# A change to a kernel

A Trainium2 kernel in raw Bass. Each change is traced through the code before it is run; then its result is given, and at the end why.

## The kernel

This version passes the check below. Parts that the changes do not touch are left out, as marked.

~~~python
from contextlib import ExitStack
import math
import concourse.bass as bass
from concourse import mybir
ALU = mybir.AluOpType
ACT = mybir.ActivationFunctionType
AX = mybir.AxisListType
F32 = mybir.dt.float32
F16 = mybir.dt.float16
BF16 = mybir.dt.bfloat16
U8 = mybir.dt.uint8
P = 128
EPS = 1e-5
ARENA = 25 * 1024
WK_EPS = 1e-9
K_CAP = 60.0
SP_CAP = 30.0
XS = 2.0 ** 11
W0S = 2.0 ** -4
W1S = 2.0 ** -9
FS = 4.0 * 2.0 ** 2
ZS = 2.0 ** -21
SEM_NAMES = """
x_loaded wq_loaded wr_loaded k0_loaded mix_loaded scal_loaded wa_loaded wk_loaded wb_loaded ident_ready const_ready rank_clear signs_ready chan_ready chain mix_ready w1_ready signs_used k0_joined const_done
square_turned square_ready absmax_ready absmax_turned absmax_diag absmax_spread absmax_all scales_ready prep_turned prep_high prep_out prep_sbuf
bn_done
a_stat a_vareps a_rstd a_centred a_xn a_xnT a_prev a_xh a_xm a_xl a_k a_v a_r a_ek a_ekm a_kv a_scanK a_scanV
# ... lines 28 to 33 left out
def build(nc, A, out):
    B, T, C = A["L0_attn_x"].shape
    SEQ = 512 // T
    N = SEQ * T
    J = N // P
    G = B * T // N
    F = A["L0_ffn_k0"].shape[1]
    FC = F // P
    POOLED = 2
    DI = A["L1_attn_W_in"].shape[1] // 2
    IC = DI // P
    DS = A["L1_attn_W_dt"].shape[0]
    TAPS = A["L1_attn_conv_w"].shape[2]
    NR, E, _ = A["L1_ffn_routed_up"].shape
    NS = A["L1_ffn_shared_up"].shape[0]
    TOP_K = 4
    UC = (NS + NR) * E // P
    RC = NR * E // P
    assert G % 2 == 0
    GP = 3
    GV = RC - GP
    I_IN, I_UP, I_RW, I_WX, I_DT, I_CW, I_CB = range(7)
    NSC = 7
    XC_S, C_FAC, B_FAC, D_FAC = range(4)
    x_d = A["L0_attn_x"].rearrange("b t c -> (b t) c").rearrange("(g p j) c -> g p (j c)", p=P, j=J)
    out_d = out.rearrange("b t c -> (b t) c").rearrange("(g p j) c -> g p (j c)", p=P, j=J)
    with ExitStack() as ctx:
        def sb(name, shape, dt=F32):
            return ctx.enter_context(nc.sbuf_tensor(name, shape, dt))
        sem = {n: ctx.enter_context(nc.semaphore(n)) for n in SEM_NAMES}
        bank = [ctx.enter_context(nc.psum_tensor(f"bank{i}", [P, 512], F32)) for i in range(8)]
        x_all = sb("x_all", [P, G * N])
        ident = sb("ident", [P, P])
        ones = sb("ones", [P, P])
        neghalf = sb("neghalf", [P, J])
        epsc = sb("epsc", [P, J])
        wsq = sb("wsq", [P, 4, P])
        k0_u = sb("k0_u", [P, 2, F], U8)
        k1_u = sb("k1_u", [P, FC, F], U8)
        k2_u = sb("k2_u", [P, FC, P], U8)
        scal = sb("scal", [P, 3])
        chan = sb("chan", [P, 3])
        w_in = sb("w_in", [P, 2 * DI])
        cw = sb("cw", [P, IC, TAPS])
        cb = sb("cb", [P, IC])
        bdt = sb("bdt", [P, IC])
        wx = sb("wx", [P, IC, 2 * DS + DI])
        wdt = sb("wdt", [P, DI])
        w_out = sb("w_out", [P, IC, P])
        up_n = sb("up_n", [P, UC, P])
        dn_n = sb("dn_n", [P, UC, P])
        rw_n = sb("rw_n", [NR, P])
        wsqT = sb("wsqT", [P, 4, P])
        w0 = sb("w0", [P, F], F16)
        w0d = sb("w0d", [P, F])
        w1 = sb("w1", [P, FC, F], F16)
        w2 = sb("w2", [P, FC, P], F16)
        sg_ = sb("sg_", [P, 2])
        sab = sb("sab", [P, 2])
        w0c = sb("w0c", [P, 1])
        w1c = sb("w1c", [P, 2])
        c3 = sb("c3", [P, 4])
        tch = sb("tch", [P, 4])
        dec = sb("dec", [P, T])
        upH = sb("upH", [P, UC * P], F16)
        upL = sb("upL", [P, UC * P], F16)
        rwH = sb("rwH", [P, NR], F16)
        rwL = sb("rwL", [P, NR], F16)
        w_inH = sb("w_inH", [P, 2 * DI], F16)
        w_inL = sb("w_inL", [P, 2 * DI], F16)
        amax = sb("amax", [P, NSC])
        amx = sb("amx", [P, 1])
        adiag = sb("adiag", [P, NSC])
        pow2 = sb("pow2", [P, NSC])
        wsc = sb("wsc", [P, NSC])
        inv = sb("inv", [P, NSC])
        xinv = sb("xinv", [P, 3])
        bnd = sb("bnd", [P, 2])
        fac = sb("fac", [P, 4])
        cws = sb("cws", [P, IC, TAPS])
        dnT = sb("dnT", [P, UC * P])
        wcH = sb("wcH", [P, IC, DI], F16)
        wcL = sb("wcL", [P, IC, DI], F16)
        wbs = sb("wbs", [P, IC])
        s1 = sb("s1", [P, IC, DS + 1])
        s1W = sb("s1W", [P, IC, P], F16)
        s2W = sb("s2W", [P, DI], F16)
        s2B = sb("s2B", [P, P], F16)
        st = sb("st", [P, J, 6])
        mv = sb("mv", [P, J, 2])
        ve = sb("ve", [P, J])
        rstd = sb("rstd", [P, J])
        xn = sb("xn", [P, J, P])
        xh = sb("xh", [P, N], F16)
        xl = sb("xl", [P, N], F16)
        xh_ = sb("xh_", [P, N], F16)
        xl_ = sb("xl_", [P, N], F16)
        thf = sb("thf", [P, N])
        gp = sb("gp", [P, N])
        sg = sb("sg", [P, N])
        prev = sb("prev", [P, SEQ, T])
        Pk = sb("Pk", [P, SEQ, T + 1])
        Pv = sb("Pv", [P, SEQ, T + 1])
        pe_ = sb("pe_", [P, J, NR + TOP_K])
        arena = sb("arena", [P, ARENA])
        used = {0: 0, 1: 0}
        def tile(layer, shape, dt=F32):
            size = math.prod(shape[1:]) * (2 if dt in (F16, BF16) else 4) // 4
            flat = arena[0:shape[0], used[layer]:used[layer] + size]
            used[layer] += size
            flat = flat if dt == F32 else flat.bitcast(dt)
            names = "abcd"[:len(shape) - 1]
            if len(names) == 1:
                return flat
            return flat.rearrange(f"p ({' '.join(names)}) -> p {' '.join(names)}", **dict(zip(names, shape[1:])))
        xm = tile(0, [P, N])
        ek = tile(0, [P, N])
# ... lines 151 to 177 left out
        gate = tile(1, [P, N])
        act = tile(1, [P, UC, N])
        prod = tile(1, [P, RC, N])
        xdt = tile(1, [P, IC, N])
# ... lines 182 to 186 left out
        H = tile(1, [P, IC, N])
# ... lines 188 to 202 left out
        loads_b = [
            (w_in[:, :], A["L1_attn_W_in"]),
            (cw[:, :, :], A["L1_attn_conv_w"].rearrange("(k p) a t -> p k (a t)", p=P)),
            (cb[:, :], A["L1_attn_conv_b"].rearrange("(k p) -> p k", p=P)),
            (bdt[:, :], A["L1_attn_b_dt"].rearrange("(k p) -> p k", p=P)),
            (wx[:, :, :], A["L1_attn_W_x"].rearrange("(k p) m -> p k m", p=P)),
            *((wdt[r + 1:r + 1 + DS, :], A["L1_attn_W_dt"]) for r in range(0, P, 32)),
            (w_out[:, :, :], A["L1_attn_W_out"].rearrange("(k p) m -> p k m", p=P)),
            (up_n[:, 0, :], A["L1_ffn_shared_up"].rearrange("s e h -> (s e) h")),
            (up_n[:, 1:UC, :], A["L1_ffn_routed_up"].rearrange("r e h -> (r e) h").rearrange("(p k) h -> p k h", k=RC)),
            (dn_n[:, 0, :].rearrange("h (s e) -> h s e", e=E), A["L1_ffn_shared_down"].rearrange("s h e -> h s e")),
            (dn_n[:, 1:UC, :].rearrange("h k (r e) -> h (k r) e", e=E),
             A["L1_ffn_routed_down"].rearrange("r h e -> h r e")),
            (rw_n[:, :], A["L1_ffn_router_w"]),
        ]
        WQ_ALL, WR_ALL, WS_ALL, WA_ALL, WK_ALL, WB_ALL = (
# ... lines 219 to 225 left out
        UB, NB = len(up_b), len(up_b) + len(dn_b)
# ... lines 227 to 233 left out
        def after(eng, semaphore, value):
            if not (isinstance(value, int) and value <= 0):
                eng.wait_ge(semaphore, value)
        def has(n):
            return not isinstance(n, int) or 0 <= n < G
        def at_most(n):
            return min(n, G) if isinstance(n, int) else n
        def bodies(eng, body, between={}):
            def peeled(n):
                body(n)
                if n in between:
                    between[n]()
            for n in range(3):
                peeled(n)
            with eng.Fori(3, G - 1) as n:
                body(n)
            for n in range(G - 1, G + 2):
                peeled(n)
        def paired(eng, body):
            for n in range(3):
                body(n, n % 2)
            with eng.Fori(0, (G - 4) // 2) as i:
                body(2 * i + 3, 1)
                body(2 * i + 4, 0)
            for n in range(G - 1, G + 2):
                body(n, n % 2)
        TAP_ORDER = ((0, 0), (0, 1), (1, 0), (0, 2), (1, 1), (1, 2))
        CONV_AT = {kt: i + 1 for i, kt in enumerate(TAP_ORDER)}
        CONV_DONE = [CONV_AT[k, TAPS - 2] for k in range(IC)]
        def xs_of(n):
            return x_all[:, bass.ds(n * N, N)]
        def seqs(ap):
            return ap.rearrange("p (s t) -> p s t", s=SEQ)
        @block.sync
        def _(sp):
# ... lines 269 to 277 left out
            for dst, src in loads_b:
                sp.dma_start(dst, src, allow_slow_non_contiguous=dst.shape[1] == IC).then_inc(sem["wb_loaded"], 16)
            with sp.Fori(2, G) as n:
                sp.wait_ge(sem["x_loaded"], n * 16)
                sp.dma_start(xs_of(n), x_d[bass.ds(n, 1)].rearrange("g p f -> (g p) f")).then_inc(sem["x_loaded"], 16)
            def store(n):
                sp.wait_ge(sem["b_out"], n + 1)
                dst = out_d[n] if isinstance(n, int) else out_d[bass.ds(n, 1)].rearrange("g p f -> (g p) f")
                sp.dma_start(dst, xs_of(n)).then_inc(sem["stored"], 16)
# ... lines 287 to 292 left out
        def _(pool):
            g = nc.gpsimd
            for dst, src in loads_k:
                pool.dma_start(dst, src).then_inc(sem["wk_loaded"], 16)
            g.memset(ident[:, :], 0.0).then_inc(sem["const_ready"], 1)
            pool.wait_ge(sem["const_ready"], 1)
            g.affine_select(out=ident[:, :], in_=ident[:, :], compare_op=ALU.not_equal, fill=1.0, base=0,
                            pattern=[[-1, P]], channel_multiplier=1).then_inc(sem["ident_ready"], 1)
            g.memset(epsc[:, :], EPS).then_inc(sem["const_ready"], 1)
            g.memset(neghalf[:, :], -0.5).then_inc(sem["const_ready"], 1)
            pool.wait_ge(sem["const_ready"], 3)
            def spread_of_rows(n, ph):
                pool.wait_ge(sem[ph + "stat"], n + 1)
                g.tensor_tensor(ve[:, :], mv[:, :, 1], epsc[:, :], ALU.add).then_inc(sem[ph + "vareps"], 1)
                pool.wait_ge(sem[ph + "vareps"], n + 1)
                g.tensor_tensor(rstd[:, :], ve[:, :], neghalf[:, :], ALU.pow).then_inc(sem[ph + "rstd"], 1)
            def normalise_step(n, ph, step):
                if step == 0:
                    spread_of_rows(n, ph)
                elif step == 1:
                    after(pool, sem[ph + "xnT"], n)
                    g.tensor_tensor(xn[:, :, :], xs_of(n).rearrange("p (j c) -> p j c", j=J),
                                    mv[:, :, 0:1].to_broadcast([P, J, P]), ALU.subtract).then_inc(sem[ph + "centred"], 1)
                else:
                    pool.wait_ge(sem[ph + "rstd"], n + 1)
                    pool.wait_ge(sem[ph + "centred"], n)
                    g.tensor_tensor(xn[:, :, :], xn[:, :, :], rstd[:, :].unsqueeze(2).to_broadcast([P, J, P]),
                                    ALU.mult).then_inc(sem[ph + "xn"], 1)
            def normalise(n, ph):
                for step in range(3):
                    normalise_step(n, ph, step)
            spread_of_rows(0, "a_")
            g.memset(wdt[:, :], 0.0).then_inc(sem["rank_clear"], 1)
            g.memset(s1W[:, :, :], 0.0).then_inc(sem["rank_clear"], 1)
            g.memset(s2B[:, :], 0.0).then_inc(sem["rank_clear"], 1)
            g.memset(ones[:, :], 1.0).then_inc(sem["const_ready"], 1)
            g.memset(prev[:, :, 0:1], 0.0).then_inc(sem["const_ready"], 1)
            g.memset(Pk[:, :, 0:1], 0.0).then_inc(sem["const_ready"], 1)
            g.memset(Pv[:, :, 0:1], 0.0).then_inc(sem["const_ready"], 1)
            g.memset(amax[:, :], 0.0).then_inc(sem["const_ready"], 1)
            g.memset(pe_[:, :, NR:], -1.0).then_inc(sem["const_ready"], 1)
            pool.wait_ge(sem["wk_loaded"], WK_ALL)
            pool.wait_ge(sem["w1_ready"], 1)
            g.tensor_scalar(w1[:, :, :], k1_u[:, :, :], w1c[:, 0:1], w1c[:, 1:2], ALU.mult, ALU.add)
            g.tensor_scalar(w2[:, :, :], k2_u[:, :, :], 2.0, -1.0, ALU.mult, ALU.add).then_inc(sem["w1_ready"], 1)
            def layer0(n):
                f, m = n, n - 1
                if has(m):
                    for j in range(POOLED):
                        pool.wait_ge(sem["a_hi1"], FC * m + j + 1)
                        g.tensor_tensor(hl[:, 1, j, :], relu[:, j, :], hh[:, 1, j, :], ALU.subtract).then_inc(sem["a_low"], 1)
                    pool.wait_ge(sem["a_rec"], m + 1)
                    pool.wait_ge(sem["a_ysr"], m + 1)
                    after(pool, sem["a_s"], m)
                    g.tensor_tensor(ya[:, :], ysr[:, :], rec[:, :], ALU.mult).then_inc(sem["a_y"], 1)
                if has(f) and has(f + 1):
                    normalise(f + 1, "a_")
                if has(f):
                    pool.wait_ge(sem["a_wkc"], f + 1)
                    pool.wait_ge(sem["a_scanK"], f + 1)
                    g.tensor_tensor(seqs(wk[:, :]), seqs(wkc[:, :]), Pk[:, :, 0:T], ALU.add).then_inc(sem["a_wk"], 1)
                    pool.wait_ge(sem["a_kvc"], f + 1)
                    pool.wait_ge(sem["a_scanV"], f + 1)
                    g.tensor_tensor(seqs(wkv[:, :]), seqs(kvc[:, :]), Pv[:, :, 0:T], ALU.add).then_inc(sem["a_wkv"], 1)
                    pool.wait_ge(sem["a_wkv"], f + 1)
                    pool.wait_ge(sem["a_sr"], f + 1)
                    g.tensor_tensor(ysr[:, :], wkv[:, :], sr[:, :], ALU.mult).then_inc(sem["a_ysr"], 1)
            bodies(pool, layer0, {G - 1: lambda: spread_of_rows(0, "b_")})
            def spread_gates(n):
                wide = [P, J, NR, P // NR]
                pool.wait_ge(sem["b_gt"], n + 1)
                pool.wait_ge(sem["b_rs"], n + 1)
                after(pool, sem["b_gtT"], n)
                g.tensor_tensor(gx[:, :, :, :], gt[:, :, :].unsqueeze(3).to_broadcast(wide),
                                rs[:, :].unsqueeze(2).unsqueeze(3).to_broadcast(wide), ALU.mult).then_inc(sem["b_gx"], 1)
            def layer1(n):
                f, m = n, n - 1
                if has(m):
                    for c in range(GP):
                        pool.wait_ge(sem["b_act"], UC * m + c + 2)
                        after(pool, sem["b_down"], UC * m)
                        pool.wait_ge(sem["b_gate"], m + 1)
                        g.tensor_tensor(prod[:, c, :], act[:, c + 1, :], gate[:, :], ALU.mult).then_inc(sem["b_actp"], 1)
                if has(f) and has(f + 1):
                    spread_of_rows(f + 1, "b_")
                if has(f):
                    spread_gates(f)
            bodies(pool, layer1)
        @block.scalar
        def _(actv):
            a = nc.scalar
            actv.dma_start(*load_mix).then_inc(sem["mix_loaded"], 16)
            for dst, src in loads_s:
                actv.dma_start(dst, src).then_inc(sem["scal_loaded"], 16)
            for dst, src in loads_a:
                actv.dma_start(dst, src).then_inc(sem["wa_loaded"], 16)
            def square_out(half):
                actv.wait_ge(sem["square_turned"], half + 1)
                a.activation(wsqT[:, 2 * half:2 * half + 2, :].rearrange("p a b -> p (a b)"),
                             (b_S, b_F)[half][:, 0:2 * P], ACT.Copy).then_inc(sem["square_ready"], 1)
            square_out(0)
            actv.wait_ge(sem["scal_loaded"], WS_ALL)
            a.activation(sg_[:, :], scal[:, 0:2], ACT.Sign).then_inc(sem["signs_ready"], 1)
            actv.wait_ge(sem["mix_ready"], 1)
            def channel_factors():
                actv.wait_ge(sem["wa_loaded"], WA_ALL)
                a.activation(tch[:, 0:1], chan[:, 0:1], ACT.Exp).then_inc(sem["chan_ready"], 1)
                actv.wait_ge(sem["chan_ready"], 1)
                a.activation(tch[:, 1:2], tch[:, 0:1], ACT.Exp, scale=-1.0).then_inc(sem["chan_ready"], 1)
                a.activation(tch[:, 2:3], chan[:, 1:2], ACT.Exp).then_inc(sem["chan_ready"], 1)
                square_out(1)
            def high(layer, n, j):
                actv.wait_ge(sem[("a_z0", "a_z1")[layer]], FC * n + j + 1)
                if layer:
                    after(actv, sem["a_f"], n)
                src = b_Z[layer][j][:, :]
                if layer and j < POOLED:
                    after(actv, sem["a_low"], POOLED * n)
                    a.activation(relu[:, j, :], src, ACT.Relu).then_inc(sem["a_relu"], 1)
                    actv.wait_ge(sem["a_relu"], POOLED * n + j + 1)
                    src = relu[:, j, :]
                a.activation(hh[:, layer, j, :], src, ACT.Relu).then_inc(sem[("a_hi0", "a_hi1")[layer]], 1)
            def layer0(n):
                f, m = n, n - 1
                if has(f):
                    actv.wait_ge(sem["a_xnT"], f + 1)
                    after(actv, sem["a_xm"], f)
                    a.activation(prev[:, :, 1:T], seqs(b_T[:, :])[:, :, 0:T - 1], ACT.Copy,
                                 scale=tch[:, 3:4]).then_inc(sem["a_prev"], 1)
                    after(actv, sem["a_z0"], FC * f)
                    a.activation(xh[:, :], b_T[:, :], ACT.Copy, scale=XS).then_inc(sem["a_xh"], 1)
                    if isinstance(f, int) and f == 0:
                        channel_factors()
                if has(m):
                    high(1, m, 0)
                    high(1, m, 1)
                if has(f):
                    actv.wait_ge(sem["a_k"], f + 1)
                    after(actv, sem["a_ekm"], f)
                    a.activation(ek[:, :], b_K[:, :], ACT.Exp).then_inc(sem["a_ek"], 1)
                if has(m):
                    high(1, m, 2)
                if isinstance(f, int) and f == 0:
                    for j in range(FC):
                        high(0, 0, j)
                if has(f):
                    actv.wait_ge(sem["a_ekm"], f + 1)
                    after(actv, sem["a_wk"], f)
                    a.activation(wkc[:, :], ekm[:, :], ACT.Copy, scale=tch[:, 2:3], bias=WK_EPS).then_inc(sem["a_wkc"], 1)
                if has(m):
                    high(1, m, 3)
                if has(f):
                    actv.wait_ge(sem["a_kv"], f + 1)
                    after(actv, sem["a_wkv"], f)
                    a.activation(kvc[:, :], kv[:, :], ACT.Copy, scale=tch[:, 2:3]).then_inc(sem["a_kvc"], 1)
                    actv.wait_ge(sem["a_r"], f + 1)
                    a.activation(thr[:, :], b_RX[:, :], ACT.Tanh, scale=0.5).then_inc(sem["a_thr"], 1)
                    if not (isinstance(f, int) and f == 0):
                        high(0, f, 0)
                    actv.wait_ge(sem["a_thr"], f + 1)
                    after(actv, sem["a_ysr"], f)
                    a.activation(sr[:, :], thr[:, :], ACT.Copy, scale=0.5, bias=0.5).then_inc(sem["a_sr"], 1)
                    if not (isinstance(f, int) and f == 0):
                        high(0, f, 1)
                        high(0, f, 2)
                        high(0, f, 3)
                if has(m):
                    actv.wait_ge(sem["a_f"], m + 1)
                    after(actv, sem["a_gp"], m)
                    if isinstance(m, int) and m == 0:
                        actv.wait_ge(sem["const_done"], 2)
                    a.activation(thf[:, :], b_F[:, :], ACT.Tanh, scale=c3[:, 2:3]).then_inc(sem["a_thf"], 1)
            def weights():
                turned_high(0)
                actv.wait_ge(sem["scales_ready"], 1)
                for i in range(UB):
                    actv.wait_ge(sem["prep_turned"], i + 1)
                    w = min(UC * P - 4 * i * P, 4 * P)
                    last = a.activation(upH[:, 4 * i * P:4 * i * P + w], (b_K, b_V)[i % 2][:, 0:w], ACT.Copy,
                                        scale=wsc[:, I_UP:I_UP + 1])
                    if i == UB - 1:
                        last = a.activation(rwH[:, :], (b_K, b_V)[i % 2][:, w:w + NR], ACT.Copy, scale=wsc[:, I_RW:I_RW + 1])
                    last.then_inc(sem["prep_high"], 1)
            def turned_high(n, par=0, ps=q_T):
                actv.wait_ge(sem["b_xnT"], n + 1)
                after(actv, sem["b_up"], UC * (n - 1))
                a.activation((xh, xh_)[par][:, :], ps[:, :], ACT.Copy, scale=XS).then_inc(sem["b_xh"], 1)
            bodies(actv, layer0, {G: weights})
            GELU_SET, EXP_SET, SILU_SET = "gelu_and_others", "natural_log_exp_and_others", "silu_and_others"
            def layer1(n, par):
                f, m, t = n, n - 1, n - 2
                def gates_out():
                    actv.wait_ge(sem["b_gtT"], f + 1)
                    after(actv, sem["b_actg"], GV * f)
                    after(actv, sem["b_actp"], GP * f)
                    a.activation(gate[:, :], q_Q[:, :], ACT.Copy).then_inc(sem["b_gate"], 1)
                def ffn_silu():
                    actv.wait_ge(sem["b_down"], UC * (t + 1))
                    after(actv, sem["b_sg"], t)
                    a.activation(gp[:, :], q_F[:, :], ACT.Silu).then_inc(sem["b_g"], 1)
                def conv_input(k):
                    actv.wait_ge(sem["b_xin"], IC * f + k + 1)
                    after(actv, sem["b_conv"], IC * f * (TAPS - 1))
                    after(actv, sem["b_xc"], IC * f)
                    a.activation(u[:, k, :], q_U[k][:, :], ACT.Identity, scale=cws[:, k, TAPS - 1:TAPS],
                                 bias=cb[:, k:k + 1]).then_inc(sem["b_u0"], 1)
                def res_silu(k):
                    actv.wait_ge(sem["b_res"], IC * f + k + 1)
                    if has(t):
                        actv.wait_ge(sem["b_cr"], IC * t + k + 1)
                    a.activation(r[:, par, k, :], (q_T, q_S)[k][:, :], ACT.Silu,
                                 scale=xinv[:, I_IN:I_IN + 1]).then_inc(sem["b_r"], 1)
                def high_z():
                    actv.wait_ge(sem["b_z"], m + 1)
                    after(actv, sem["b_b"], m)
                    a.activation(z[:, :], q_D[0][:, :], ACT.Copy, scale=ZS).then_inc(sem["b_zh"], 1)
                def step_size(k):
                    actv.wait_ge(sem["b_d"], IC * m + k + 1)
                    after(actv, sem["b_delta"], IC * m)
                    a.activation(xdt[:, k, :], q_D[1 - k][:, :], ACT.Identity, scale=fac[:, D_FAC:D_FAC + 1],
                                 bias=bdt[:, k:k + 1]).then_inc(sem["b_xdt"], 1)
                def conv_silu(k):
                    actv.wait_ge(sem["b_conv"], IC * f * (TAPS - 1) + CONV_DONE[k])
                    if has(t):
                        actv.wait_ge(sem["b_bx"], IC * t + IC)
                    a.activation(xc[:, par, k, :], u[:, k, :], ACT.Silu).then_inc(sem["b_xc"], 1)
                def exponential(k):
                    actv.wait_ge(sem["b_xdt"], IC * m + k + 1)
                    a.activation(e_[:, k, :], xdt[:, k, :], ACT.Exp).then_inc(sem["b_e"], 1)
                def logarithm(k):
                    actv.wait_ge(sem["b_em"], IC * m + k + 1)
                    a.activation(e_[:, k, :], e_[:, k, :], ACT.Ln, bias=1.0).then_inc(sem["b_ln"], 1)
                def high_xc(k):
                    actv.wait_ge(sem["b_xc"], IC * f + k + 1)
                    after(actv, sem["b_c"], IC * f)
                    a.activation(xch[:, k, :], xc[:, par, k, :], ACT.Copy, scale=fac[:, XC_S:XC_S + 1]).then_inc(sem["b_xch"], 1)
                def gelu(c):
                    actv.wait_ge(sem["b_up"], UC * f + c + 1)
                    if has(m):
                        if c > GP:
                            actv.wait_ge(sem["b_actg"], GV * m + c - GP)
                        elif c:
                            actv.wait_ge(sem["b_actp"], GP * m + c)
                        else:
                            actv.wait_ge(sem["b_down"], UC * m + 1)
                    a.activation(act[:, c, :], q_U[(c + 1) % 2][:, :], ACT.Gelu, scale=xinv[:, I_UP:I_UP + 1]).then_inc(sem["b_act"], 1)
                if has(t):
                    ffn_silu()
# ... lines 541 to 559 left out
                if has(f):
                    actv.wait_ge(sem["b_lg"], f + 1)
                    after(actv, sem["b_gt"], f)
                    a.activation(pe_[:, :, 0:NR], lg[:, :, :], ACT.Exp, scale=xinv[:, I_RW:I_RW + 1]).then_inc(sem["b_pe"], 1)
                    high_xc(0)
                if has(m):
# ... lines 566 to 581 left out
        def _(dve):
            v = nc.vector
            steps = [0]
            def link(ins):
                steps[0] += 1
                ins.then_inc(sem["chain"], 1)
                dve.wait_ge(sem["chain"], steps[0])
            def row_stats(n):
                for j in range(J):
                    last = v.bn_stats(st[:, j, :], x_all[:, bass.ds(n * N + j * P, P)])
                last.then_inc(sem["bn_done"], 1)
            def row_moments(ready):
                for j in range(J):
                    last = v.bn_aggr(mv[:, j, :], st[:, j, :])
                last.then_inc(ready, 1)
# ... lines 597 to 600 left out
            def links(*instructions):
                for ins in instructions:
                    steps[0] += 1
                    ins.then_inc(sem["chain"], 1)
                dve.wait_ge(sem["chain"], steps[0])
            dve.wait_ge(sem["mix_loaded"], 16)
            v.tensor_scalar(tch[:, 3:4], chan[:, 2:3], -1.0, 1.0, ALU.mult, ALU.add).then_inc(sem["mix_ready"], 1)
            def normalised(n, ph):
                dve.wait_ge(sem[ph + "rstd"], n + 1)
                after(dve, sem[ph + "xnT"], n)
                for j in range(J):
                    last = v.tensor_scalar(xn[:, j, :], x_all[:, bass.ds(n * N + j * P, P)], mv[:, j, 0:1],
                                           rstd[:, j:j + 1], ALU.subtract, ALU.mult)
                last.then_inc(sem[ph + "xn"], 1)
# ... lines 615 to 619 left out
            v.tensor_scalar(w0c[:, :], sg_[:, 0:1], 2.0 * W0S, None, ALU.mult).then_inc(sem["signs_used"], 1)
            dve.wait_ge(sem["const_ready"], 5)
            dve.wait_ge(sem["k0_loaded"], 16)
            v.tensor_tensor(w0d[:, :], k0_u[:, 0, :], k0_u[:, 1, :], ALU.subtract).then_inc(sem["k0_joined"], 1)
            def signed_weights():
                dve.wait_ge(sem["signs_used"], 1)
                dve.wait_ge(sem["k0_joined"], 1)
                links(v.tensor_scalar(w0[:, :], w0d[:, :], w0c[:, 0:1], None, ALU.mult),
                      v.tensor_tensor(c3[:, 0:1], sab[:, 0:1], sab[:, 1:2], ALU.mult))
                v.scalar_tensor_tensor(c3[:, 1:2], c3[:, 0:1], FS, scal[:, 2:3], ALU.mult,
                                       ALU.mult).then_inc(sem["const_done"], 1)
            def decays():
                dve.wait_ge(sem["const_ready"], 7)
                dve.wait_ge(sem["chan_ready"], 3)
                dve.wait_ge(sem["const_done"], 1)
                v.tensor_scalar(c3[:, 2:3], c3[:, 1:2], 0.5, None, ALU.mult)
                v.tensor_scalar(dec[:, 0:P], ones[:, :], tch[:, 1:2], None, ALU.mult)
                v.tensor_scalar(dec[:, P:T], ones[:, 0:T - P], tch[:, 1:2], None, ALU.mult).then_inc(sem["const_done"], 1)
            def low(layer, n, j):
                dve.wait_ge(sem[("a_hi0", "a_hi1")[layer]], FC * n + j + 1)
                v.scalar_tensor_tensor(hl[:, layer, j, :], b_Z[layer][j][:, :], 0.0, hh[:, layer, j, :],
                                       ALU.max, ALU.subtract).then_inc(sem[("a_lo0", "a_lo1")[layer]], 1)
            def layer0(n):
                f, m, t = n, n - 1, n - 2
                ahead = has(f) and has(f + 1)
                if has(f):
                    dve.wait_ge(sem["a_xh"], f + 1)
                    after(dve, sem["a_r"], f)
                    v.scalar_tensor_tensor(xm[:, :], b_T[:, :], chan[:, 2:3], prev[:, :, :].rearrange("p s t -> p (s t)"),
                                           ALU.mult, ALU.add).then_inc(sem["a_xm"], 1)
                    if isinstance(f, int) and f == 0:
                        v.scalar_tensor_tensor(xl[:, :], b_T[:, :], XS, xh[:, :], ALU.mult,
                                               ALU.subtract).then_inc(sem["a_xl"], 1)
                        signed_weights()
                    if ahead:
# ... lines 655 to 657 left out
                        dve.wait_ge(sem["bn_done"], f + 2)
                    if not (isinstance(f, int) and f == 0):
                        dve.wait_ge(sem["a_z0"], FC * f)
                        v.scalar_tensor_tensor(xl[:, :], b_T[:, :], XS, xh[:, :], ALU.mult,
# ... lines 662 to 671 left out
                if has(f):
# ... lines 673 to 678 left out
                    v.tensor_tensor(kv[:, :], ekm[:, :], b_V[:, :], ALU.mult).then_inc(sem["a_kv"], 1)
                if isinstance(f, int) and f == 0:
                    for j in range(FC):
                        low(0, 0, j)
                    decays()
                    dve.wait_ge(sem["const_done"], 2)
                if has(m):
                    v.reciprocal(rec[:, N // 2:], wk[:, N // 2:]).then_inc(sem["a_rec"], 1)
                    low(1, m, 2)
                    low(1, m, 3)
                if has(f):
                    after(dve, sem["a_wk"], f)
                    for s in range(SEQ):
                        last = v.tensor_tensor_scan(Pk[:, s, 1:], dec[:, :], ekm[:, s * T:(s + 1) * T], 0.0,
                                                    ALU.mult, ALU.add)
                    last.then_inc(sem["a_scanK"], 1)
                if isinstance(f, int) and f == 1:
                    largest()
                if has(f):
                    dve.wait_ge(sem["a_kv"], f + 1)
                    after(dve, sem["a_wkv"], f)
                    for s in range(SEQ):
                        last = v.tensor_tensor_scan(Pv[:, s, 1:], dec[:, :], kv[:, s * T:(s + 1) * T], 0.0,
                                                    ALU.mult, ALU.add)
                    last.then_inc(sem["a_scanV"], 1)
                if has(f) and not (isinstance(f, int) and f == 0):
                    low(0, f, 0)
                    low(0, f, 1)
                    low(0, f, 2)
                    low(0, f, 3)
                if has(m):
                    dve.wait_ge(sem["a_thf"], m + 1)
                    after(dve, sem["a_sg"], m)
                    v.scalar_tensor_tensor(gp[:, :], thf[:, :], 1.0, b_F[:, :], ALU.add, ALU.mult).then_inc(sem["a_gp"], 1)
                    dve.wait_ge(sem["a_gp"], m + 1)
                    dve.wait_ge(sem["a_s"], m + 1)
                    after(dve, sem["a_sgT"], m)
                    v.scalar_tensor_tensor(sg[:, :], b_S[:, :], c3[:, 2:3], gp[:, :], ALU.mult, ALU.mult).then_inc(sem["a_sg"], 1)
            def magnitudes():
                flat = "p a b -> p (a b)"
                dve.wait_ge(sem["wb_loaded"], WB_ALL)
                dve.wait_ge(sem["const_ready"], 9)
                for i, w in ((I_IN, w_in[:, :]), (I_UP, up_n[:, :, :].rearrange(flat)), (I_RW, rw_n[:, :]),
                             (I_WX, wx[:, :, :].rearrange(flat)), (I_DT, wdt[:, :]),
                             (I_CW, cw[:, :, :].rearrange(flat)), (I_CB, cb[:, :])):
                    v.tensor_reduce(amax[0:w.shape[0], i:i + 1], w, AX.X, ALU.max,
                                    apply_absolute_value=True).then_inc(sem["absmax_ready"], 1)
            def largest():
                dve.wait_ge(sem["absmax_turned"], 1)
                link(v.tensor_reduce(amx[0:NSC, :], b_S[0:NSC, 0:P], AX.X, ALU.max))
                v.tensor_scalar(adiag[0:NSC, :], ident[0:NSC, 0:NSC], amx[0:NSC, 0:1], None,
                                ALU.mult).then_inc(sem["absmax_diag"], 1)
            def col(t, i):
                return t[:, i:i + 1]
            def scales():
                flat = "p a b -> p (a b)"
                dve.wait_ge(sem["absmax_spread"], 1)
                v.tensor_copy(amax[:, :], b_RX[:, 0:NSC]).then_inc(sem["absmax_all"], 1)
                dve.wait_ge(sem["absmax_all"], 1)
                def pow2_of(dst, src):
                    return v.tensor_scalar(dst.bitcast(mybir.dt.int32), src.bitcast(mybir.dt.int32), 0x7F800000,
                                           None, ALU.bitwise_and)
                links(v.scalar_tensor_tensor(col(bnd, 0), col(amax, I_CW), float(TAPS * P), col(amax, I_IN), ALU.mult, ALU.mult),
                      v.tensor_reduce(wbs[:, :], wx[:, :, DS:2 * DS], AX.X, ALU.add))
                links(v.tensor_tensor(col(bnd, 0), col(bnd, 0), col(amax, I_CB), ALU.add),
                      v.tensor_scalar(pow2[:, :], amax[:, :], 1e-12, None, ALU.max))
                links(v.tensor_scalar(col(bnd, 0), col(bnd, 0), 1e-12, None, ALU.max), pow2_of(pow2[:, :], pow2[:, :]))
                links(pow2_of(col(bnd, 1), col(bnd, 0)),
                      v.tensor_scalar(inv[:, :], pow2[:, :], 2.0 ** -13, None, ALU.mult))
                links(v.tensor_scalar(col(bnd, 1), col(bnd, 1), 2.0 ** -13, None, ALU.mult),
                      v.reciprocal(wsc[:, :], inv[:, :]),
                      v.tensor_scalar(xinv[:, :], inv[:, 0:3], 1.0 / XS, None, ALU.mult))
                links(v.reciprocal(col(fac, XC_S), col(bnd, 1)),
                      v.tensor_tensor(col(fac, C_FAC), col(inv, I_WX), col(bnd, 1), ALU.mult),
                      v.tensor_scalar(cws[:, :, :].rearrange(flat), cw[:, :, :].rearrange(flat), col(xinv, I_IN), None,
                                      ALU.mult))
                v.tensor_scalar(col(fac, B_FAC), col(fac, C_FAC), DS / ZS, None, ALU.mult)
                v.scalar_tensor_tensor(col(fac, D_FAC), col(fac, C_FAC), 1.0 / ZS, col(inv, I_DT),
                                       ALU.mult, ALU.mult).then_inc(sem["scales_ready"], 1)
            def matrices():
                flat = "p a b -> p (a b)"
                dve.wait_ge(sem["scales_ready"], 1)
                dve.wait_ge(sem["a_xn"], G)
# ... lines 762 to 765 left out
                def halves(high, low, src, factor):
                    link(v.tensor_scalar(high, src, factor, None, ALU.mult))
                    return v.scalar_tensor_tensor(low, src, factor, high, ALU.mult, ALU.subtract)
                halves(w_inH[:, :], w_inL[:, :], w_in[:, :], col(wsc, I_IN))
                halves(wcH[:, :, :], wcL[:, :, :], wx[:, :, 2 * DS:], col(wsc, I_WX))
                dve.wait_ge(sem["rank_clear"], 3)
                links(v.tensor_scalar(s1[:, :, 0], wbs[:, :], 1.0 / DS, None, ALU.mult),
                      v.tensor_copy(s1[:, :, 1:], wx[:, :, 0:DS]),
                      v.tensor_scalar(s2W[:, :], wdt[:, :], col(wsc, I_DT), None, ALU.mult))
                for r in (0, 32, 64, 96):
                    last = v.tensor_scalar(s1W[:, :, r:r + DS + 1], s1[:, :, :], col(wsc, I_WX), None, ALU.mult)
                links(last)
                v.scalar_tensor_tensor(s1W[:, :, 96:96 + DS + 1], s1[:, :, :], col(wsc, I_WX), s1W[:, :, 96:96 + DS + 1],
                                       ALU.mult, ALU.subtract)
                v.scalar_tensor_tensor(s2W[64:96, :], wdt[64:96, :], wsc[64:96, I_DT:I_DT + 1], s2W[64:96, :],
                                       ALU.mult, ALU.subtract)
                for r in (0, 32, 96):
                    last = v.memset(s2B[r:r + 1, :], 1.0)
                last.then_inc(sem["prep_sbuf"], 1)
            def turned_matrices():
                flat = "p a b -> p (a b)"
                turned_low(0)
                for i in range(NB):
                    ps = (b_K, b_V)[i % 2]
                    b = i if i < UB else i - UB
                    w = min(UC * P - 4 * b * P, 4 * P)
                    part = slice(4 * b * P, 4 * b * P + w)
                    if i < UB:
                        dve.wait_ge(sem["prep_high"], i + 1)
                        last = v.scalar_tensor_tensor(upL[:, part], ps[:, 0:w], col(wsc, I_UP), upH[:, part],
                                                      ALU.mult, ALU.subtract)
                    else:
                        dve.wait_ge(sem["prep_turned"], i + 1)
                        last = v.tensor_copy(dnT[:, part], ps[:, 0:w])
                    if i == UB - 1:
                        last = v.scalar_tensor_tensor(rwL[:, :], ps[:, w:w + NR], col(wsc, I_RW), rwH[:, :],
                                                      ALU.mult, ALU.subtract)
                    last.then_inc(sem["prep_out"], 1)
            def turned_low(n, par=0, ps=q_T):
                dve.wait_ge(sem["b_xh"], n + 1)
                after(dve, sem["b_up"], UC * (n - 1))
                v.scalar_tensor_tensor((xl, xl_)[par][:, :], ps[:, :], XS, (xh, xh_)[par][:, :], ALU.mult, ALU.subtract).then_inc(sem["b_xl"], 1)
            bodies(dve, layer0, {0: magnitudes, 1: scales, G - 1: matrices, G: turned_matrices})
# ... lines 809 to 822 left out
            def gates(n):
                dve.wait_ge(sem["b_rep"], n + 1)
                v.tensor_tensor(gt[:, :, :], pe_[:, :, 0:NR], rep[:, :, 0:NR], ALU.subtract).then_inc(sem["b_gt"], 1)
            def conv(n, k, t):
                if t == 0:
                    dve.wait_ge(sem["b_u0"], IC * n + k + 1)
                else:
                    dve.wait_ge(sem["b_conv"], IC * n * (TAPS - 1) + CONV_AT[k, t - 1])
                back = TAPS - 1 - t
                uk = seqs(u[:, k, :])[:, :, back:]
                v.scalar_tensor_tensor(uk, seqs(q_U[k][:, :])[:, :, 0:T - back], cws[:, k, t:t + 1], uk, ALU.mult, ALU.add)\
                    .then_inc(sem["b_conv"], 1)
            def layer1(n, par):
                f, m, t = n, n - 1, n - 2
                ahead = has(f) and has(f + 1)
                def gated(c):
                    dve.wait_ge(sem["b_act"], UC * m + c + 2)
                    after(dve, sem["b_down"], UC * m)
                    dve.wait_ge(sem["b_gate"], m + 1)
                    v.tensor_tensor(prod[:, c, :], act[:, c + 1, :], gate[:, :],
                                    ALU.mult).then_inc(sem["b_actg"], 1)
                def low_z():
                    dve.wait_ge(sem["b_zh"], m + 1)
                    v.scalar_tensor_tensor(z[32:64, :], q_D[0][32:64, :], ZS, z[32:64, :], ALU.mult,
                                           ALU.subtract).then_inc(sem["b_zl"], 1)
                def cap(k):
                    dve.wait_ge(sem["b_e"], IC * m + k + 1)
                    v.tensor_scalar(e_[:, k, :], e_[:, k, :], math.exp(SP_CAP), None, ALU.min).then_inc(sem["b_em"], 1)
                def softplus(k):
                    dve.wait_ge(sem["b_ln"], IC * m + k + 1)
                    v.tensor_tensor(delta[:, k, :], xdt[:, k, :], e_[:, k, :], ALU.max).then_inc(sem["b_delta"], 1)
                def output_weight(k):
                    dve.wait_ge(sem["b_c"], IC * m + k + 1)
                    dve.wait_ge(sem["b_r"], IC * m + k + 1)
                    after(dve, sem["b_y"], IC * m)
                    v.scalar_tensor_tensor(cr[:, k, :], q_D[1 - k][:, :], fac[:, C_FAC:C_FAC + 1], r[:, 1 - par, k, :],
                                           ALU.mult, ALU.mult).then_inc(sem["b_cr"], 1)
                def low_xc(k):
                    dve.wait_ge(sem["b_xch"], IC * f + k + 1)
                    v.scalar_tensor_tensor(xcl[:, k, :], xc[:, par, k, :], fac[:, XC_S:XC_S + 1], xch[:, k, :],
                                           ALU.mult, ALU.subtract).then_inc(sem["b_xcl"], 1)
                def scan_input(k):
                    v.scalar_tensor_tensor(bx[:, k, :], q_T[:, :], fac[:, B_FAC:B_FAC + 1], xc[:, 1 - par, k, :],
                                           ALU.mult, ALU.mult).then_inc(sem["b_bx"], 1)
                def state(k):
                    dve.wait_ge(sem["b_bx"], IC * m + k + 1)
                    dve.wait_ge(sem["b_delta"], IC * m + k + 1)
                    after(dve, sem["b_y"], IC * m)
                    for s in range(SEQ):
                        w = slice(s * T, (s + 1) * T)
                        last = v.tensor_tensor_scan(H[:, k, w], delta[:, k, w], bx[:, k, w], 0.0, ALU.mult, ALU.add)
                    last.then_inc(sem["b_scan"], 1)
                def output(k):
                    dve.wait_ge(sem["b_cr"], IC * m + k + 1)
                    dve.wait_ge(sem["b_scan"], IC * m + k + 1)
                    after(dve, sem["b_s"], m)
                    v.tensor_tensor(yb[:, k, :], H[:, k, :], cr[:, k, :], ALU.mult).then_inc(sem["b_y"], 1)
# ... lines 880 to 944 left out
        def _(pe):
            def mm(ps, lhsT, rhs, start=True, stop=True):
                return nc.tensor.matmul(ps, lhsT, rhs, start=start, stop=stop)
            def split3(ps, wh, wl, h, l):
                mm(ps, wh, h, True, False)
                mm(ps, wh, l, False, False)
                return mm(ps, wl, h, False, True)
            def turn_rows(ps):
                for j in range(J):
                    last = nc.tensor.transpose(ps[:, j::J], xn[:, j, :], ident[:, :])
                return last
            def turn_back(ps):
                for j in range(J):
                    last = nc.tensor.transpose(ps[:, j * P:(j + 1) * P], sg[:, j::J], ident[:, :])
                return last
            pe.wait_ge(sem["wq_loaded"], WQ_ALL)
            pe.wait_ge(sem["ident_ready"], 1)
            def square_turned(half):
                for i in range(2):
                    last = nc.tensor.transpose((b_S, b_F)[half][:, i * P:(i + 1) * P], wsq[:, 2 * half + i, :], ident[:, :])
                last.then_inc(sem["square_turned"], 1)
            square_turned(0)
            def layer0(n):
                f, m, t = n, n - 1, n - 2
                def hidden0(j):
                    if j < 2:
                        pe.wait_ge(sem[("a_ek", "a_kv")[j]], f + 1)
                    elif has(m):
                        pe.wait_ge(sem["a_lo1"], (FC - POOLED) * m + j - POOLED + 1)
                    mm(b_Z[0][j][:, :], w0[:, j * P:(j + 1) * P], xh[:, :], True, False)
                    mm(b_Z[0][j][:, :], w0[:, j * P:(j + 1) * P], xl[:, :], False, True).then_inc(sem["a_z0"], 1)
                def hidden1(j):
                    if j < 2:
                        pe.wait_ge(sem["a_lo0"], FC * m + FC)
                    else:
                        pe.wait_ge(sem["a_relu"], POOLED * m + j - 1)
                    for k in range(FC):
                        w = w1[:, k, j * P:(j + 1) * P]
                        mm(b_Z[1][j][:, :], w, hh[:, 0, k, :], k == 0, False)
                        last = mm(b_Z[1][j][:, :], w, hl[:, 0, k, :], False, k == FC - 1)
                    last.then_inc(sem["a_z1"], 1)
# ... lines 986 to 1015 left out
                if isinstance(f, int) and f == 1:
                    pe.wait_ge(sem["absmax_ready"], NSC)
                    pe.wait_ge(sem["square_ready"], 1)
                    nc.tensor.transpose(b_S[0:NSC, 0:P], amax[:, :], ident[:, :]).then_inc(sem["absmax_turned"], 1)
                if has(f):
                    if has(t):
# ... lines 1022 to 1049 left out
            def weights():
                pe.wait_ge(sem["b_xn"], 1)
                turn_rows(q_T).then_inc(sem["b_xnT"], 1)
                for i, batch in enumerate(batches):
                    if i >= 2:
                        pe.wait_ge(sem["prep_out"], i - 1)
                    col = 0
                    for src, width in batch:
                        rows, cols = src.shape[0], src.shape[1]
                        last = nc.tensor.transpose((b_K, b_V)[i % 2][0:cols, col:col + rows], src, ident[0:rows, 0:rows])
                        col += rows
                    last.then_inc(sem["prep_turned"], 1)
            bodies(pe, layer0, {G: weights})
            def xc_product(ps, wh, wl, i):
                w = slice(i * P, (i + 1) * P)
                for k in range(IC):
                    mm(ps[:, :], wh[:, k, w], xch[:, k, :], k == 0, False)
                    mm(ps[:, :], wh[:, k, w], xcl[:, k, :], False, False)
                    last = mm(ps[:, :], wl[:, k, w], xch[:, k, :], False, k == IC - 1)
                return last
            DOWN_BEHIND = {1: 5, 3: 6, 6: 7, 7: 8}
            def layer1(n, par):
                f, m, t = n, n - 1, n - 2
                XH, XL = (xh, xh_)[par], (xl, xl_)[par]
                def product_in(ps, i):
                    w = slice(i * P, (i + 1) * P)
                    return split3(ps[:, :], w_inH[:, w], w_inL[:, w], XH[:, :], XL[:, :])
                def conv_in(i):
                    if has(m):
                        pe.wait_ge(sem["b_act"], UC * m + UC - 1 + i)
                    product_in(q_U[i], i).then_inc(sem["b_xin"], 1)
                def residual_in(i):
                    if i == 0:
                        after(pe, sem["b_bx"], IC * m)
                    elif has(t):
                        pe.wait_ge(sem["b_sg"], t + 1)
                    product_in((q_T, q_S)[i], IC + i).then_inc(sem["b_res"], 1)
                def low_rank():
                    after(pe, sem["b_cr"], IC * m)
                    for k in range(IC):
                        mm(q_D[0][:, :], s1W[:, k, :], xch[:, k, :], k == 0, False)
                        last = mm(q_D[0][:, :], s1W[:, k, :], xcl[:, k, :], False, k == IC - 1)
                    last.then_inc(sem["b_z"], 1)
                def steps(i):
                    pe.wait_ge(sem["b_zl"], m + 1)
                    mm(q_D[1 - i][:, :], s2W[:, i * P:(i + 1) * P], z[:, :]).then_inc(sem["b_d"], 1)
                def output_weights(i):
                    pe.wait_ge(sem["b_xdt"], IC * m + i + 1)
                    xc_product(q_D[1 - i], wcH, wcL, i).then_inc(sem["b_c"], 1)
                def expert_in(c):
                    if c >= 2:
                        pe.wait_ge(sem["b_act"], UC * f + c - 1)
                    else:
                        pe.wait_ge(sem["b_conv"], IC * f * (TAPS - 1) + CONV_DONE[1 - c])
                    w = slice(c * P, (c + 1) * P)
                    split3(q_U[(c + 1) % 2][:, :], upH[:, w], upL[:, w], XH[:, :], XL[:, :]).then_inc(sem["b_up"], 1)
                def expert_out(c):
                    if c > GP:
                        pe.wait_ge(sem["b_actg"], GV * m + c - GP)
                    elif c:
                        pe.wait_ge(sem["b_actp"], GP * m + c)
                    else:
                        pe.wait_ge(sem["b_act"], UC * m + 1)
                        after(pe, sem["b_g"], m)
                    h = prod[:, c - 1, :] if c else act[:, 0, :]
                    mm(q_F[:, :], dnT[:, c * P:(c + 1) * P], h, c == 0, c == UC - 1).then_inc(sem["b_down"], 1)
                def gates_turned():
                    pe.wait_ge(sem["b_gx"], f + 1)
                    pe.wait_ge(sem["b_lg"], f + 1)
                    if has(t):
                        pe.wait_ge(sem["b_out"], t + 1)
                    for j in range(J):
                        last = nc.tensor.transpose(q_Q[:, j::J], gx[:, j, :, :].rearrange("p r i -> p (r i)"), ident[:, :])
                    last.then_inc(sem["b_gtT"], 1)
# ... lines 1124 to 1188 left out
_INS = ["L0_attn_x", "L0_attn_time_decay", "L0_attn_time_first", "L0_attn_time_mix", "L0_attn_Wk", "L0_attn_Wv",
# ... lines 1190 to 1193 left out
def kernel(**inputs):
# ... lines 1195 to 1200 left out
    for name in _INS:
# ... lines 1202 to 1205 left out
        args[name] = nc.dram_tensor(f"in_{name}", a.shape, _mybir.dt.from_np(a.dtype), kind="ExternalInput").ap()
    out = nc.dram_tensor("out_0", inputs["L0_attn_x"].shape, F32, kind="ExternalOutput").ap()
# ... lines 1208 to 1211 left out
~~~

## The check

Each version is built for the chip and then run in the instruction-level simulator with its race detector on. The run must end, and the outputs must be finite and agree with the reference within bounds. A version can fail by a data race, a semaphore race, a deadlock, NaN or inf, wrong values, a read of memory that it has not written, or a refusal by the build. The simulator fills memory that was never written with NaN and refuses most reads of bytes that still belong to an earlier tile. The race detector takes semaphore waits and drains, with what follows from them, as order. Queue order serves between TensorE's matmuls and transposes, except in the row-tile case below; on another engine it does not order a compute instruction's write after an earlier compute instruction's read, whatever the distance. It also counts as data races, when nothing orders them, two engines on one PSUM bank and 32-partition quadrant, reads included; two matmuls from different row tiles of one tiling mode into one bank and quadrant; and two Pool instructions in which different Q7 cores both read or both write the same 16 partitions, the cores being counted from each operand's start partition. A wait on an engine's compute instruction covers its earlier compute instructions. Most reads of SBUF or PSUM bytes last written under another tensor's name are refused, padding included.

## Change 1, to the kernel above

~~~diff
--- before.py
+++ after.py
@@ -102,6 +102,7 @@
         w_inH = sb("w_inH", [P, 2 * DI], F16)
         w_inL = sb("w_inL", [P, 2 * DI], F16)
         amax = sb("amax", [P, NSC])
+        absw = sb("absw", [P, UC * P])
         amx = sb("amx", [P, 1])
         adiag = sb("adiag", [P, NSC])
         pow2 = sb("pow2", [P, NSC])
@@ -412,6 +413,13 @@
                     actv.wait_ge(sem["a_relu"], POOLED * n + j + 1)
                     src = relu[:, j, :]
                 a.activation(hh[:, layer, j, :], src, ACT.Relu).then_inc(sem[("a_hi0", "a_hi1")[layer]], 1)
+            def bounds():
+                flat = "p a b -> p (a b)"
+                actv.wait_ge(sem["wb_loaded"], WB_ALL)
+                actv.wait_ge(sem["const_ready"], 9)
+                for i, w in ((I_UP, up_n[:, :, :].rearrange(flat)), (I_RW, rw_n[:, :]), (I_DT, wdt[:, :])):
+                    a.activation(absw[0:w.shape[0], 0:w.shape[1]], w, ACT.Abs,
+                                 accum_out=amax[0:w.shape[0], i:i + 1]).then_inc(sem["absmax_ready"], 1)
             def layer0(n):
                 f, m = n, n - 1
                 if has(f):
@@ -430,6 +438,8 @@
                     actv.wait_ge(sem["a_k"], f + 1)
                     after(actv, sem["a_ekm"], f)
                     a.activation(ek[:, :], b_K[:, :], ACT.Exp).then_inc(sem["a_ek"], 1)
+                if isinstance(f, int) and f == 1:
+                    bounds()
                 if has(m):
                     high(1, m, 2)
                 if isinstance(f, int) and f == 0:
@@ -718,8 +728,7 @@
                 flat = "p a b -> p (a b)"
                 dve.wait_ge(sem["wb_loaded"], WB_ALL)
                 dve.wait_ge(sem["const_ready"], 9)
-                for i, w in ((I_IN, w_in[:, :]), (I_UP, up_n[:, :, :].rearrange(flat)), (I_RW, rw_n[:, :]),
-                             (I_WX, wx[:, :, :].rearrange(flat)), (I_DT, wdt[:, :]),
+                for i, w in ((I_IN, w_in[:, :]), (I_WX, wx[:, :, :].rearrange(flat)),
                              (I_CW, cw[:, :, :].rearrange(flat)), (I_CB, cb[:, :])):
                     v.tensor_reduce(amax[0:w.shape[0], i:i + 1], w, AX.X, ALU.max,
                                     apply_absolute_value=True).then_inc(sem["absmax_ready"], 1)
~~~

### Trace

1. The diff, hunk by hunk.
 - Hunk 1 adds `absw`, an SBUF tensor `[P, UC * P]` in F32.
 - Hunk 2 adds `bounds()` on ScalarE. It waits on `wb_loaded` and `const_ready`, then runs three `ACT.Abs` activations over `up_n`, `rw_n` and `wdt`. They write `absw[0:rows, 0:cols]`, put `accum_out` into columns `I_UP`, `I_RW`, `I_DT` of `amax`, and each adds 1 to `absmax_ready`.
 - Hunk 3 calls `bounds()` in ScalarE's `layer0(1)`, after the `ek` exponential and before `high(1, m, 2)`.
 - Hunk 4 drops those three columns from VectorE's `magnitudes()`, which keeps `I_IN`, `I_WX`, `I_CW`, `I_CB`.

2. Space. `absw` costs UC·512 bytes per partition; UC = 9, suggested by `DOWN_BEHIND`'s top value 8, would give 4608. `x_all` depends on G, whose input shape is not printed, so no total can be formed. The growth is small, and nothing printed shows an overflow.

3. Legality of the operands. Sources, outputs and `accum_out` are all F32 in SBUF, starting at partition 0. The Trainium skill's ScalarE page says an ACTIVATE can give an accumulator output, which adds results along the free dimension. Sizes are `[128, UC*128]`, `[NR, 128]` and `[128, DI]`. The slices of `absw` fit if DI ≤ UC·128; with IC = 2, as the two-entry tuples of PSUM banks imply, DI = 256 fits.

4. Who writes what the new instructions read? `up_n`, `rw_n` and four row groups of `wdt` come from `loads_b`, and `actv.wait_ge(sem["wb_loaded"], WB_ALL)` is the same total that VectorE waits for. The rest of `wdt` is cleared by Pool before the increments of `const_ready`. Counting those: ident 1, epsc 2, neghalf 3, ones 4, prev 5, Pk 6, Pv 7, amax 8, pe_ 9. The wait for 9 thus covers the clearing of `wdt` and of `amax`. For `rw_n` only rows 0 to NR-1 are loaded, and only those are read. The lower rows of `amax[:, I_RW]` keep Pool's zero, so the transpose reads written bytes.

5. Does a sum in place of a maximum spoil values? `scales()` forms `pow2`, then `inv = pow2 * 2^-13` and `wsc = 1/inv`. The factor cancels later: `xinv[I_UP]` in Gelu, `xinv[I_RW]` in Exp, `inv[I_DT]` inside `D_FAC`. Take 1152 weights of deviation s: the sum is near 920s, `pow2` near 512s, and a typical scaled weight near 16. The fp16 high half leaves a residue below about 2^-7, and the low half resolves that far beyond ten bits. The sum is never below the maximum, so overflow is not nearer. `bnd` reads `I_CW`, `I_IN`, `I_CB`, which stay maxima. Values survive on the printed lines; `top_four` is left out.

6. Is the `absmax_ready` count still exact? VectorE supplies 4 and ScalarE 3, and TensorE waits for `NSC` = 7. That value needs every increment of both engines, so no mix of fewer can meet it. Writes go to distinct columns of `amax`. VectorE's later `tensor_copy(amax[:, :], ...)` waits for `absmax_spread`, downstream of the transpose and so of all 7.

7. Can TensorE and ScalarE wait on each other? TensorE's wait for 7 sits in its `layer0(1)`. ScalarE reaches `bounds()` there after `a_xnT` 2, `high(1, 0, 0)` and `high(1, 0, 1)` (needing `a_z1` 2), and `a_k` 2. If TensorE issues those products before its wait, ScalarE gets through. Lines 986 to 1015 hold that part and are left out. The printed `hidden1(2)` and `hidden1(3)` need `a_relu` 1 and 2, both raised before `bounds()`. `high(1, 0, 2)` is delayed but the loads and Pool's memsets do not depend on it. No printed line makes a cycle; the point stays open.

8. What do the three new activations do to one another? All write `absw` from row 0, column 0:
 - i = I_UP writes rows 0–127, columns 0 to UC·128-1;
 - i = I_RW writes rows 0 to NR-1, columns 0–127;
 - i = I_DT writes rows 0–127, columns 0 to DI-1.
 So `absw[0:NR, 0:128]` is written three times, and the third write overlaps the first over all 128 rows.

9. Is there order between these writes? Each ends in `.then_inc(sem["absmax_ready"], 1)`, but the loop has no `wait_ge` on that semaphore. The only ScalarE waits are the two ahead of the loop, and neither depends on an Abs. The check takes semaphore waits and drains as order, and grants queue order to TensorE. The Trainium skill's PSUM page calls ScalarE's queue a strict FIFO, which states issue order. Its ScalarE page says back-to-back ACTIVATEs overlap by about 93 ns, so a successor can begin before its predecessor is complete. The second and third writes therefore overlap an earlier one with nothing ordering them.

10. Does any other wait fall between them? ScalarE's next wait on later work is in `high(1, 0, 2)`, after the loop. TensorE's wait for 7 orders the transpose after all three but not the three among themselves. That nobody reads `absw` removes the effect on values, not the overlap of two unordered writes.

11. Weighing. Reads, counts, scale arithmetic and operand kinds hold. The possible cycle rests on lines left out. The unordered rewrites of `absw` occur on every schedule, since the three are adjacent on one queue with no wait. The remaining doubt is whether the detector counts write after write on one ScalarE queue, as its rule names write after read explicitly. The forecast is a data race on `absw`, met in `bounds()` at the second Abs.

Verdict before the run: it fails with a data race (chance of passing: 36 in 100).

### Result

The version failed with a data race.

~~~text
RaceCondition: Single-core race (core 0)
WRITE(absw) without proper synchronization with prior op WRITE(absw) which is Activation instruction #31, but this WRITE is only synchronized with Activation instructions through #28.
Prior Instruction I-475 : ACT Activation wait:S[const_ready]>=9 out=[dt.float32@absw_set:[[1152, 128], [1, 1152]], dt.float32@amax_set+1:[[7, 128], [1, 1]]] in=[dt.float32@up_n_set:[[1152, 128], [1, 1152]], 0, 1, 0] func=ActivationFunctionType.Abs  update:S[absmax_ready]++1
Current Instruction I-476 : ACT Activation out=[dt.float32@absw_set:[[1152, 16], [1, 128]], dt.float32@amax_set+2:[[7, 16], [1, 1]]] in=[dt.float32@rw_n_set:[[128, 16], [1, 128]], 0, 1, 0] func=ActivationFunctionType.Abs  update:S[absmax_ready]++1
~~~

## Trying a fix

Steps 8 and 9 found this fault. I-475 is the `I_UP` Abs, writing 1152 columns of `absw` on 128 partitions; I-476 is the `I_RW` Abs, rewriting 128 columns on 16 partitions. The order known reaches only #28, while the first write is #31. The `I_DT` Abs needs the same cure.

~~~diff
--- before.py
+++ after.py
@@ -23,5 +23,5 @@
 SEM_NAMES = """
 x_loaded wq_loaded wr_loaded k0_loaded mix_loaded scal_loaded wa_loaded wk_loaded wb_loaded ident_ready const_ready rank_clear signs_ready chan_ready chain mix_ready w1_ready signs_used k0_joined const_done
-square_turned square_ready absmax_ready absmax_turned absmax_diag absmax_spread absmax_all scales_ready prep_turned prep_high prep_out prep_sbuf
+square_turned square_ready absmax_ready absmax_sums absmax_turned absmax_diag absmax_spread absmax_all scales_ready prep_turned prep_high prep_out prep_sbuf
 bn_done
 a_stat a_vareps a_rstd a_centred a_xn a_xnT a_prev a_xh a_xm a_xl a_k a_v a_r a_ek a_ekm a_kv a_scanK a_scanV
@@ -418,7 +418,8 @@
                 actv.wait_ge(sem["wb_loaded"], WB_ALL)
                 actv.wait_ge(sem["const_ready"], 9)
-                for i, w in ((I_UP, up_n[:, :, :].rearrange(flat)), (I_RW, rw_n[:, :]), (I_DT, wdt[:, :])):
+                for c, (i, w) in enumerate(((I_UP, up_n[:, :, :].rearrange(flat)), (I_RW, rw_n[:, :]), (I_DT, wdt[:, :]))):
+                    after(actv, sem["absmax_sums"], c)
                     a.activation(absw[0:w.shape[0], 0:w.shape[1]], w, ACT.Abs,
-                                 accum_out=amax[0:w.shape[0], i:i + 1]).then_inc(sem["absmax_ready"], 1)
+                                 accum_out=amax[0:w.shape[0], i:i + 1]).then_inc(sem["absmax_sums"], 1)
             def layer0(n):
                 f, m = n, n - 1
@@ -1024,5 +1025,6 @@
                     hidden1(3)
                 if isinstance(f, int) and f == 1:
-                    pe.wait_ge(sem["absmax_ready"], NSC)
+                    pe.wait_ge(sem["absmax_ready"], NSC - 3)
+                    pe.wait_ge(sem["absmax_sums"], 3)
                     pe.wait_ge(sem["square_ready"], 1)
                     nc.tensor.transpose(b_S[0:NSC, 0:P], amax[:, :], ident[:, :]).then_inc(sem["absmax_turned"], 1)
~~~

`absmax_sums` is raised by ScalarE alone, so waits for 1 and 2 prove the earlier Abs complete before `absw` is rewritten. TensorE now needs 4 from VectorE and 3 from ScalarE, the same seven writes to `amax`. No SBUF is added, only one semaphore. The run reached I-476, which speaks against a cycle ahead of `bounds()`. What remains is a fault the race hid, chiefly values scaled by sums instead of maxima. Chance of passing: 86 in 100.

The patched version passed the check.

The run confirms that waits on `absmax_sums` order the three Abs activations and that TensorE's waits for 4 and 3 are met; the patched version was not run on a chip. The patch cures the fault by real order. It gives up the overlap of neighbouring activations in `bounds()` and takes one more semaphore, but keeps the change whole. The two split waits were not tested apart.

## Why change 1 failed

The deciding rule comes from the message: on ScalarE, queue order does not order a write after an earlier write. Before the change these reductions needed no such order among themselves, since `magnitudes()` wrote only separate columns of `amax` and had no scratch output.

No printed line reads `absw`. On a chip either order of these writes would leave the outputs alike, so only the checker objects here (not run on a chip).

The trace in hindsight. The forecast was right, by the true cause, which steps 8 and 9 decided. The guess of UC = 9 in step 2 is confirmed by the message. Step 2's sum was left open, and step 7 rested on left-out lines. The patched version passes with the call of `bounds()` in its place, `absw` at its size and the same seven increments, three of them now on a semaphore of their own. That settles the space doubt and, in the simulator, the possible cycle and the sum used as a bound. The message also settles step 11's doubt: write after write on ScalarE is counted. Step 4 is loose in one place: Pool clears `wdt` after the first three increments of `const_ready` and before the fourth, so the wait for 9 still covers it. The trace named no second fault.

To carry over. When a loop of ScalarE instructions sends a discarded main output to a shared scratch tensor, check whether the output slices overlap and whether a semaphore wait or a drain orders them, even if nothing reads the scratch.
